# A change to a kernel

A Trainium2 kernel in Tile for eight cores. Each change is traced through the code before it is run; then its result is given, and at the end why.

## The inputs

From the reference program:

~~~python
kernel_name = 'mk_decoder_preln_d1_seqx_r4_6eade0'
~~~

The reference program's inputs, by name, type and shape, before any split over the cores:

~~~text
x: bfloat16 [8, 256, 256]
ctx_768: bfloat16 [8, 77, 192]
L0_attn_w_qkv: bfloat16 [768, 256]
L0_attn_w_proj: bfloat16 [256, 256]
L0_attn_b_proj: bfloat16 [256]
L0_attn_q_gamma: bfloat16 [16]
L0_attn_q_beta: bfloat16 [16]
L0_attn_k_gamma: bfloat16 [16]
L0_attn_k_beta: bfloat16 [16]
L0_xattn_Wq: bfloat16 [256, 256]
L0_xattn_bq: bfloat16 [256]
L0_xattn_Wk: bfloat16 [192, 256]
L0_xattn_bk: bfloat16 [256]
L0_xattn_Wv: bfloat16 [192, 256]
L0_xattn_bv: bfloat16 [256]
L0_xattn_W1: bfloat16 [256, 512]
L0_xattn_b1: bfloat16 [512]
L0_xattn_W2: bfloat16 [512, 256]
L0_xattn_b2: bfloat16 [256]
L0_ffn_wg: bfloat16 [8, 256]
L0_ffn_w1: bfloat16 [8, 512, 256]
L0_ffn_w3: bfloat16 [8, 512, 256]
L0_ffn_w2: bfloat16 [8, 256, 512]
~~~

## The kernel

This version passes the check below. Parts that the changes do not touch are left out, as marked.

~~~python
import numpy as np
import ml_dtypes
import concourse.bass as bass
from concourse import mybir
F32 = mybir.dt.float32
F16 = mybir.dt.float16
BF16 = mybir.dt.bfloat16
U16 = mybir.dt.uint16
U32 = mybir.dt.uint32
ACT = mybir.ActivationFunctionType
ALU = mybir.AluOpType
AX = mybir.AxisListType
RG = [list(range(8))]
def input_shard_spec():
    b3 = (("core_a", "core_b", "hbm"), None, None)
    return {
        "x": b3,
        "ctx_768": b3,
        "L0_ffn_w1": b3,
        "L0_ffn_w3": b3,
        "L0_ffn_w2": b3,
    }
def _consts():
    bf = ml_dtypes.bfloat16
    ident = np.eye(128, dtype=np.float32)
# ... lines 26 to 32 left out
    cosT = np.tile(np.cos(emb).T, (8, 1))
    sgn = np.where(np.arange(128) % 16 < 8, -1.0, 1.0)[:, None]
    sinT = np.tile(np.sin(emb).T, (8, 1)) * sgn
    def raw(a, dt):
        return np.ascontiguousarray(a.astype(dt)).view(np.uint16)
    c1 = np.concatenate([raw(ident, np.float16), raw(cmat, bf), raw(cmat @ swap, bf),
                         raw(ident, bf), raw(blk / 16.0, bf)], 1)
# ... lines 40 to 42 left out
    cf = np.concatenate([cf, np.tile(np.arange(8, dtype=np.float32), (128, 1))], 1)
    c2 = np.concatenate([raw(cf, np.float32), raw(cosT, np.float16), raw(sinT, np.float16)], 1)
    return c1, c2
def kernel(tc, ins, outs):
    nc = tc.nc
    V, S, P, G = nc.vector, nc.scalar, nc.tensor, nc.gpsimd
    out = outs[0]
    c1_np, c2_np = _consts()
    c1_d = nc.inline_tensor(c1_np, name="c1")
    c2_d = nc.inline_tensor(c2_np, name="c2")
    with tc.sbuf_pool(name="sb", bufs=1) as sb, \
            tc.sbuf_pool(name="wk", bufs=3) as wk, \
# ... lines 55 to 59 left out
        def T(shape, dt, name):
            return sb.tile(shape, dt, name=name)
        def W(shape, dt, name, bufs=None):
            return wk.tile(shape, dt, name=name, **({"bufs": bufs} if bufs else {}))
        def PA(dt=F32, n=512):
            return pa.tile([128, n], dt, name="pa_t")
        def PB(dt=F32, n=512, b=0):
            return (pb0, pb1, pb2)[b].tile([128, n], dt, name=f"pb{b}_t")
        x_sb = T([128, 2, 256], BF16, "x_sb")
        wqkv = T([128, 6, 256], BF16, "wqkv")
        c1 = T([128, 640], U16, "c1")
        c2 = T([128, 536], U16, "c2")
        vrow = T([14, 144], BF16, "vrow")
        w1n = T([128, 4, 256], BF16, "w1n")
# ... lines 74 to 78 left out
        wpj = T([128, 2, 256], BF16, "wpj")
        wqx = T([128, 2, 256], BF16, "wqx")
        wg_n = T([8, 256], BF16, "wg_n")
        W1 = T([128, 2, 512], BF16, "W1")
        W2 = T([128, 4, 256], BF16, "W2")
        bpj = T([128, 256], BF16, "bpj")
        b2b = T([128, 256], BF16, "b2b")
        wq_src = ins["L0_attn_w_qkv"][:, :].rearrange("(j p) c -> p j c", p=128)
        warm = T([128, 512], BF16, "warm")
        epsv = T([128, 3], F32, "epsv")
# ... lines 89 to 92 left out
        eps5, eps6, mhalf = epsv[:, 0:1], epsv[:, 1:2], epsv[:, 2:3]
        nc.sync.dma_start(out=x_sb[:], in_=ins["x"][0].rearrange("(t p) c -> p t c", p=128))
        S.dma_start(out=c1[:], in_=c1_d[:, :])
        nc.sync.dma_start(out=wqkv[:, 0:4, :], in_=wq_src[:, 0:4, :])
        for i, n in ((0, "q_gamma"), (2, "k_gamma"), (1, "q_beta"), (3, "k_beta")):
            src = ins["L0_attn_" + n][:]
            (nc.sync if i % 2 == 0 else G).dma_start(
                out=vrow[i:i + 1, :].rearrange("o (r d) -> o r d", r=9),
                in_=src.unsqueeze(0).unsqueeze(0).to_broadcast([1, 9, 16]))
        S.preload_act_table_set("natural_log_exp_and_others")
        nc.sync.dma_start(out=c2[:], in_=c2_d[:, :])
        nc.sync.dma_start(out=w1n[:], in_=ins["L0_ffn_w1"][0].rearrange("(t p) c -> p t c", p=128))
        nc.sync.dma_start(out=wqkv[:, 4:6, :], in_=wq_src[:, 4:6, :])
        nc.sync.dma_start(out=wpj[:], in_=ins["L0_attn_w_proj"][:].rearrange("(t p) c -> p t c", p=128))
        nc.sync.dma_start(out=w3n[:], in_=ins["L0_ffn_w3"][0].rearrange("(t p) c -> p t c", p=128))
        nc.sync.dma_start(out=ctx[:], in_=ins["ctx_768"][0])
        nc.sync.dma_start(out=wkx[:], in_=ins["L0_xattn_Wk"][:].rearrange("(t p) c -> p t c", p=96))
        nc.sync.dma_start(out=wvx[:], in_=ins["L0_xattn_Wv"][:].rearrange("(t p) c -> p t c", p=96))
        nc.sync.dma_start(out=vrow[4:6, 0:128], in_=ins["L0_xattn_bq"][:].rearrange("(j p) -> j p", p=128))
        nc.sync.dma_start(out=vrow[6:8, 0:128], in_=ins["L0_xattn_bk"][:].rearrange("(j p) -> j p", p=128))
        nc.sync.dma_start(out=vrow[8:10, 0:128], in_=ins["L0_xattn_bv"][:].rearrange("(j p) -> j p", p=128))
        nc.sync.dma_start(out=vrow[10:14, 0:128], in_=ins["L0_xattn_b1"][:].rearrange("(j p) -> j p", p=128))
        nc.sync.dma_start(out=w2n[:], in_=ins["L0_ffn_w2"][0].rearrange("(t p) c -> p t c", p=128))
        nc.sync.dma_start(out=bpj[:], in_=ins["L0_attn_b_proj"][:].unsqueeze(0).to_broadcast([128, 256]))
        nc.sync.dma_start(out=wqx[:], in_=ins["L0_xattn_Wq"][:].rearrange("(t p) c -> p t c", p=128))
        nc.sync.dma_start(out=W1[:], in_=ins["L0_xattn_W1"][:].rearrange("(t p) c -> p t c", p=128))
        nc.sync.dma_start(out=W2[:], in_=ins["L0_xattn_W2"][:].rearrange("(t p) c -> p t c", p=128))
        nc.sync.dma_start(out=b2b[:], in_=ins["L0_xattn_b2"][:].unsqueeze(0).to_broadcast([128, 256]))
        nc.sync.dma_start(out=wg_n[:], in_=ins["L0_ffn_wg"][:, :])
        pwarm = pf.tile([128, 512], F32, name="pwarm")
        def fill(k, n=256):
            for _ in range(k):
                P.matmul(pwarm[:, 0:n], lhsT=warm[:, 0:128], rhs=warm[:, 0:n], start=True, stop=True)
        fill(7, 512)
        idh = c1[:, 0:128].bitcast(F16)
        ccs = c1[:, 128:384].bitcast(BF16)
        idb = c1[:, 384:512].bitcast(BF16)
        bd = c1[:, 512:640].bitcast(BF16)
        cf = c2[:, 0:24].bitcast(F32)
        cosT = c2[:, 24:280].bitcast(F16)
        sinT = c2[:, 280:536].bitcast(F16)
        mE, mO = cf[:, 0:1], cf[:, 1:2]
        iota8 = cf[:, 4:12]
        vaug = T([128, 2, 16, 17], F16, "vaug")
        v2aug = T([77, 16, 17], F16, "v2aug")
        G.memset(vaug[:, :, :, 16:17], 1.0)
        G.memset(v2aug[:, :, 16:17], 1.0)
        D = {}
        nodes = {}
        LAG = 4.0
        NB = {"a": 4, 0: 1, 1: 1, 2: 1}
        def N(name, eng, dur, fn, deps=(), al=(), at=0.0, bias=0.0):
            assert name not in nodes, name
            nodes[name] = dict(eng=eng, dur=dur, fn=fn, deps=list(deps), al=list(al), at=at, bias=bias, n=len(nodes))
        xnT = T([128, 2, 256], F16, "xnT")
        mv1 = T([128, 2, 2], F32, "mv1")
# ... lines 149 to 152 left out
        for t in range(2):
            N(("st", t), "V", .335, lambda t=t: V.bn_stats(st1[:, t, :], x_sb[:, t, :]), at=11.02)
            N(("ag", t), "V", .075, lambda t=t: V.bn_aggr(mv1[:, t, :], st1[:, t, :]), [("st", t)])
            N(("ln1", t), "S", .188, lambda t=t: S.activation(lv1[:, t:t + 1], mv1[:, t, 1:2], ACT.Ln, bias=eps5),
              [("ag", t)])
            N(("ex1", t), "S", .1, lambda t=t: S.activation(rs1[:, t:t + 1], lv1[:, t:t + 1], ACT.Exp, scale=-0.5),
              [("ln1", t)])
            N(("xn1", t), "V", .256, lambda t=t: V.tensor_scalar(
                xn1[t][:], x_sb[:, t, :], mv1[:, t, 0:1], rs1[:, t:t + 1], ALU.subtract, ALU.mult), [("ex1", t)])
            def tr1(t=t):
                pt = D["xnp", t] = PB(F16, 256, t)
                for c in range(2):
                    P.transpose(pt[:, c * 128:(c + 1) * 128], xn1[t][:, c * 128:(c + 1) * 128], idh)
            N(("tr1", t), "P", .12, tr1, [("xn1", t)], al=[(t, [("xc", t)])], at=12.1)
            N(("xc", t), "V", .2, lambda t=t: V.tensor_copy(
                xnT[:, :, t * 128:(t + 1) * 128], D["xnp", t][:].rearrange("p (c t) -> p c t", c=2)), [("tr1", t)])
        wqkT = T([128, 2, 4, 256], F16, "wqkT")
        def wqk(jj, c):
            ps = D["wqk", jj, c] = PA()
            for n_, j in enumerate((jj, jj + 2)):
                P.matmul(ps[:, n_ * 256:(n_ + 1) * 256], lhsT=wqkv[:, j, c * 128:(c + 1) * 128], rhs=ccs,
                         start=True, stop=True)
        def wqk_ev(jj, c, eng):
            (S.copy if eng == "S" else V.tensor_copy)(
                wqkT[:, c, jj::2, :], D["wqk", jj, c][:].rearrange("p (n f) -> p n f", n=2))
        for jj in range(2):
            for c in range(2):
                N(("wqk", jj, c), "P", .23, lambda jj=jj, c=c: wqk(jj, c), at=12.48, al=[("a", [("wev", jj, c)])])
                N(("wev", jj, c), "S", .478, lambda jj=jj, c=c: wqk_ev(jj, c, "S"), [("wqk", jj, c)])
        vec = T([128, 18], F32, "vec")
# ... lines 183 to 185 left out
        def vecs():
            pvv = D["pvv"] = PB(BF16, 32, 2)
            P.transpose(pvv[:, 0:4], vrow[0:4, 0:128], idb[0:4, 0:4])
            P.transpose(pvv[:, 14:18], vrow[0:4, 8:136], idb[0:4, 0:4])
        def vecs_ev():
            V.tensor_copy(vec[:, 0:4], D["pvv"][:, 0:4])
            V.tensor_copy(vec[:, 14:18], D["pvv"][:, 14:18])
# ... lines 193 to 207 left out
        QEO = [T([128, 2, 2, 128], F16, f"qeo{j}") for j in range(2)]
        KT = [T([128, 512], F16, f"qr{j}") for j in range(2)]
        def qk_mm(j, n_):
            ps = PA()
            D["qk" if n_ == 0 else "qs", j] = ps
            for s_ in range(2):
                for c in range(2):
                    P.matmul(ps[:, s_ * 256:(s_ + 1) * 256],
                             lhsT=wqkT[:, c, s_ * 2 + j, n_ * 128:(n_ + 1) * 128], rhs=xnT[:, c, :],
                             start=(c == 0), stop=(c == 1))
        def q_sq(j):
            sq = D["sq", j] = W([128, 512], BF16, "sq")
            S.square(sq[:], D["qk", j][:])
        def q_var(j):
            var = D["var", j] = PB(b=j)
            P.matmul(var[:], lhsT=bd, rhs=D["sq", j][:], start=True, stop=True)
        def q_ln(j):
            lv = D["lv", j] = W([128, 512], F32, "lv")
            S.activation(lv[:], D["var", j][:], ACT.Ln, bias=eps6)
        def q_ex(j):
            rs = D["rs", j] = W([128, 512], F16, "rsq")
            S.activation(rs[:], D["lv", j][:], ACT.Exp, scale=-0.5)
        def q_b(j):
            qb = D["qb", j] = W([128, 512], F16, "qb")
            V.tensor_tensor(qb[:], D["qs", j][:], sg_[:].rearrange("p s q -> p (s q)"), ALU.mult)
        def q_a(j):
            qa = D["qa", j] = W([128, 512], F16, "qa")
            V.tensor_tensor(qa[:], D["qk", j][:], cg[:].rearrange("p s q -> p (s q)"), ALU.mult)
        def q_c(j):
            qc = D["qc", j] = W([128, 512], F16, "qc")
            V.tensor_tensor(qc[:], D["qa", j][:], D["qb", j][:], ALU.add)
        def q_d(j):
            qd = D["qd", j] = W([128, 512], F16, "qd")
            V.tensor_tensor(qd[:], D["qc", j][:], D["rs", j][:], ALU.mult)
        def q_r(j):
            V.tensor_tensor(KT[j][:], D["qd", j][:], bt[:].rearrange("p s q -> p (s q)"), ALU.add)
        def q_eo(j, eo):
            qrv = KT[j][:, 0:256].rearrange("p (t q) -> p t q", t=2)
            V.tensor_scalar(QEO[j][:, :, eo, :], qrv, (mE, mO)[eo], None, ALU.mult)
# ... lines 247 to 276 left out
        def own_ev(i, hf):
            o = hf * 512
            (S.copy if i == 0 else V.tensor_copy)(own[i][:, o:o + 512], D["own", i][:, o:o + 512])
        cc_box = []
        def bcast(i):
            if i == 0:
                cm = tc.collective(replica_groups=RG, shared_outs=[a[:] for a in allw], sems=3)
                cc_box.append(cm)
                cc_box.append(cm.__enter__())
            cc = cc_box[1]
            D["inc", i] = cc.remote_dma_broadcast_einops(allw[i][:], own[i][:], remote_sem=cc.sems[i],
                                                         repeat="R p f -> S p R f")
            if i == 2:
                for k in range(3):
                    cc.wait_inc(cc.sems[k], D["inc", k], acquire=[allw[k][:]])
                cc_box[0].__exit__(None, None, None)
# ... lines 293 to 302 left out
        def wv_T():
            pv = D["pv"] = PB(BF16, 512, 2)
            for c in range(2):
                for j in range(2):
                    P.transpose(pv[:, c * 256 + j * 128:c * 256 + (j + 1) * 128],
                                wqkv[:, 4 + j, c * 128:(c + 1) * 128], idb)
        def v_mm():
            pvt = D["v"] = PB(b=1)
            for t in range(2):
                for c in range(2):
                    P.matmul(pvt[:, t * 256:(t + 1) * 256], lhsT=xnT[:, c, t * 128:(t + 1) * 128], rhs=wvT[:, c, :],
                             start=(c == 0), stop=(c == 1))
# ... lines 315 to 320 left out
        PTs = [T([128, 2, 4, 2, 2, 128], BF16, f"PT{t}") for t in range(2)]
        def sscore(t, j, gp):
            scs = D["sc", t, j, gp] = [PA(), PA()]
            for kt in range(2):
                for gi in range(2):
                    g = gp * 2 + gi
                    P.matmul(scs[gi][:, kt * 256:(kt + 1) * 256],
                             lhsT=KT[j][32 * g:32 * g + 32, 256 + kt * 128:256 + (kt + 1) * 128],
                             rhs=QEO[j][32 * g:32 * g + 32, t, :, :], start=True, stop=True)
        def sexp(t, j, g):
            S.activation(PTs[t][:, j, g, :, :, :],
                         D["sc", t, j, g // 2][g % 2][:].rearrange("p (a b q) -> p a b q", a=2, b=2),
                         ACT.Exp, scale=0.25)
        SE, SC = [], []
# ... lines 335 to 346 left out
        yT = T([96, 2, 77], BF16, "yT")
        k2 = T([128, 2, 2, 77], F16, "k2")
        xb = T([128, 2, 256], F32, "xb")
        kb = T([128, 2, 2], F32, "kb")
        def vecs2():
            pvv2 = D["pvv2"] = PB(BF16, 32, 2)
            P.transpose(pvv2[:, 0:14], vrow[:, 0:128], idb[0:14, 0:14])
        def kb_prep():
            for eo, m in enumerate((mE, mO)):
                G.tensor_tensor(kb[:, :, eo], vec[:, 6:8], m.to_broadcast([128, 2]), ALU.mult)
        def wp_T():
            pw = D["wp"] = PB(BF16, 512, 1)
            for c in range(2):
                for j in range(2):
                    P.transpose(pw[:, c * 256 + j * 128:c * 256 + (j + 1) * 128],
                                wpj[:, j, c * 128:(c + 1) * 128], idb)
        def wg_T():
            pw = D["wg"] = PB(BF16, 512, 2)
            for c in range(2):
                P.transpose(pw[:, c * 8:c * 8 + 8], wg_n[:, c * 128:(c + 1) * 128], idb[0:8, 0:8])
        def y_T():
            pw = D["yp"] = PB(BF16, 512, 2)
            for c in range(2):
                P.transpose(pw[0:96, c * 80:c * 80 + 77], ctx[:, c * 96:(c + 1) * 96], idb[0:77, 0:77])
        def k2_mm():
            pk = D["pk"] = PB(b=2)
            for c in range(2):
                for t in range(2):
                    P.matmul(pk[:, c * 128:c * 128 + 77], lhsT=wkx[:, t, c * 128:(c + 1) * 128], rhs=yT[:, t, :],
                             start=(t == 0), stop=(t == 1))
        def k2_ev(eo):
            V.scalar_tensor_tensor(k2[:, :, eo, :], D["pk"][:, 0:256].rearrange("p (c f) -> p c f", c=2)[:, :, 0:77],
                                   (mE, mO)[eo], kb[:, :, eo].unsqueeze(2).to_broadcast([128, 2, 77]),
                                   ALU.mult, ALU.add)
        def v2_mm():
            pv2 = D["pv2"] = PB(b=2)
            for t in range(2):
                P.matmul(pv2[0:77, 0:256], lhsT=yT[:, t, :], rhs=wvx[:, t, :], start=(t == 0), stop=(t == 1))
        for t in range(2):
            N(("xb", t), "G", .623, lambda t=t: G.tensor_tensor(xb[:, t, :], x_sb[:, t, :], bpj[:], ALU.add), at=19.0)
        N("vec2", "P", .06, vecs2, at=17.6, al=[(2, ["vec2E"])])
        N("vec2E", "V", .075, lambda: V.tensor_copy(vec[:, 4:14], D["pvv2"][:, 4:14]), ["vec2"])
        N("kb", "G", .3, kb_prep, ["vec2E"])
        N("wpT", "P", .26, wp_T, ["vmm"], at=15.0, al=[(1, ["wpE"])])
        N("wpE", "V", .33, lambda: V.tensor_copy(wpT[:], D["wp"][:].rearrange("p (c f) -> p c f", c=2)), ["wpT"])
        N("wgT", "P", .06, wg_T, at=20.9, al=[(2, ["wgE"])])
        N("wgE", "V", .07, lambda: V.tensor_copy(wgT[:], D["wg"][:, 0:16].rearrange("p (c f) -> p c f", c=2)), ["wgT"])
        N("yT", "P", .12, y_T, at=16.0, al=[(2, ["yE"])])
        N("yE", "V", .145, lambda: V.tensor_copy(
            yT[:], D["yp"][0:96, 0:160].rearrange("p (c f) -> p c f", c=2)[:, :, 0:77]), ["yT"])
        N("k2", "P", .16, k2_mm, ["yE", "vec2E"], at=16.3, al=[(2, [("k2E", 0), ("k2E", 1)])])
        for eo in range(2):
            N(("k2E", eo), "V", .25, lambda eo=eo: k2_ev(eo), ["k2", "kb"])
        N("v2", "P", .26, v2_mm, ["yE"], at=16.6, al=[(2, ["v2E"])])
        N("v2E", "V", .331, lambda: V.tensor_copy(
            v2aug[:, :, 0:16], D["pv2"][0:77, 0:256].rearrange("p (h d) -> p h d", h=16)), ["v2"])
        def rstd(var, tag, act):
            rs = W([128, 1], F32, "rs_" + tag)
            if act:
                lv = W([128, 1], F32, "lv_" + tag)
                S.activation(lv[:], var, ACT.Ln, bias=eps5)
                S.activation(rs[:], lv[:], ACT.Exp, scale=-0.5)
            else:
                ve = W([128, 1], F32, "ve_" + tag)
                V.tensor_scalar(ve[:], var, 1e-5, None, ALU.add)
                G.tensor_tensor(rs[:], ve[:], mhalf, ALU.pow)
            return rs
        def chain(t, act2, act3):
            E = {}
            PT = PTs[t]
            P2 = T([77, 4, 2, 2, 128], BF16, f"P2_{t}")
            x1t = T([128, 256], F32, f"x1_{t}")
            x1bt = T([128, 256], F32, f"x1b_{t}")
            x2t = T([128, 256], F32, f"x2_{t}")
            xT2 = T([128, 2, 128], F16, f"xn2T{t}")
            q2t = T([128, 2, 128], F16, f"q2_{t}")
            x3t = T([128, 2, 128], F16, f"xn3T{t}")
            D["x2", t], D["x3", t] = x2t, x3t
            def av(g):
                if g == 0:
                    E["po"] = PB(b=t)
                po, j = E["po"], g // 4
                for h in range(2 * g, 2 * g + 2):
                    for kt in range(2):
                        P.matmul(po[:, h * 17:(h + 1) * 17], lhsT=PT[:, j, (h % 8) // 2, kt, h % 2, :],
                                 rhs=vaug[:, kt, h, :], start=(kt == 0), stop=(kt == 1))
            def recip(tag):
                pov = E["po"][:, 0:272].rearrange("p (h d) -> p h d", h=16)
                rec = E["rec"] = W([128, 16], F32, "rec" + tag)
                V.reciprocal(rec[:].unsqueeze(2), pov[:, :, 16:17])
            def norm(tag):
                pov = E["po"][:, 0:272].rearrange("p (h d) -> p h d", h=16)
                rec = E["rec"]
                on = W([128, 16, 16], F16, "on" + tag)
                V.tensor_tensor(on[:], pov[:, :, 0:16], rec[:].unsqueeze(2).to_broadcast([128, 16, 16]), ALU.mult)
                E["tr"] = on[:].rearrange("p h d -> p (h d)")
            def tr():
                pt = E["pt"] = PB(F16, 256, t)
                for c in range(2):
                    P.transpose(pt[:, c * 128:(c + 1) * 128], E["tr"][:, c * 128:(c + 1) * 128], idh)
            def cp(dst):
                V.tensor_copy(dst[:], E["pt"][:].rearrange("p (c t) -> p c t", c=2))
            def o_cp():
                E["oT"] = W([128, 2, 128], F16, "oTs")
                cp(E["oT"])
            def proj():
                pp = E["pp"] = PB(b=t)
                for c in range(2):
                    P.matmul(pp[:, 0:256], lhsT=E["oT"][:, c, :], rhs=wpT[:, c, :], start=(c == 0), stop=(c == 1))
            def stats(xt, tag):
                st = W([128, 6], F32, "st_" + tag)
                V.bn_stats(st[:], xt[:])
                mv = E["mv"] = W([128, 2], F32, "mv_" + tag)
                V.bn_aggr(mv[:], st[:])
            def x1():
                V.tensor_tensor(x1t[:], E["pp"][:, 0:256], xb[:, t, :], ALU.add)
            def r2():
                E["rs"] = rstd(E["mv"][:, 1:2], "l2", act2)
            def x1bias():
                G.tensor_tensor(x1bt[:], x1t[:], b2b[:], ALU.add)
            def xn(xt, tag):
                x = W([128, 256], F16, "xn" + tag)
                V.tensor_scalar(x[:], xt[:], E["mv"][:, 0:1], E["rs"][:], ALU.subtract, ALU.mult)
                E["tr"] = x[:]
            def q2():
                pq = E["pq"] = [PB(b=t), PA()]
                for c2 in range(2):
                    for c in range(2):
                        P.matmul(pq[c2][:, 0:128], lhsT=wqx[:, c, c2 * 128:(c2 + 1) * 128],
                                 rhs=xT2[:, c, :], start=(c == 0), stop=(c == 1))
            def q2ev0():
                V.tensor_scalar(q2t[:, 0, :], E["pq"][0][:, 0:128], vec[:, 4:5], None, ALU.add)
            def q2ev1():
                S.activation(q2t[:, 1, :], E["pq"][1][:, 0:128], ACT.Identity, bias=vec[:, 5:6])
            def xsc(gp):
                scs = E["xs", gp] = [PA(), PA()]
                for c in range(2):
                    for eo in range(2):
                        o = (c * 2 + eo) * 128
                        for gi in range(2):
                            g = gp * 2 + gi
                            P.matmul(scs[gi][0:77, o:o + 128], lhsT=k2[32 * g:32 * g + 32, c, eo, :],
                                     rhs=q2t[32 * g:32 * g + 32, c, :], start=True, stop=True)
            def xexp(g):
                S.activation(P2[:, g, :, :, :],
                             E["xs", g // 2][g % 2][0:77, :].rearrange("p (a b q) -> p a b q", a=2, b=2),
                             ACT.Exp, scale=0.25)
            def xav(g):
                if g == 0:
                    E["po"] = PB(b=t)
                for c in range(2):
                    for eo in range(2):
                        h = c * 8 + g * 2 + eo
                        P.matmul(E["po"][:, h * 17:(h + 1) * 17], lhsT=P2[:, g, c, eo, :],
                                 rhs=v2aug[:, h, :], start=True, stop=True)
            def o2ev():
                E["oT"] = W([128, 2, 128], F16, "oTx")
                for c in range(2):
                    V.tensor_scalar(E["oT"][:, c, :], E["pt"][:, c * 128:(c + 1) * 128], vec[:, 8 + c:9 + c], None, ALU.add)
            def ff1():
                ph = E["ph"] = [PB(b=t), PA()]
                for i in range(4):
                    for c in range(2):
                        P.matmul(ph[i % 2][:, (i // 2) * 128:(i // 2 + 1) * 128], lhsT=W1[:, c, i * 128:(i + 1) * 128],
                                 rhs=E["oT"][:, c, :], start=(c == 0), stop=(c == 1))
            E["hT"] = T([128, 4, 128], F16, f"hT{t}")
            def relu(i):
                hT = E["hT"]
                src = E["ph"][i % 2][:, (i // 2) * 128:(i // 2 + 1) * 128]
                if i % 2 == 0:
                    V.tensor_scalar(hT[:, i, :], src, vec[:, 10 + i:11 + i], 0.0, ALU.add, ALU.max)
                else:
                    S.activation(hT[:, i, :], src, ACT.Relu, bias=vec[:, 10 + i:11 + i])
            def ff2():
                py = E["py"] = PB(b=t)
                for i in range(4):
                    P.matmul(py[:, 0:256], lhsT=E["hT"][:, i, :], rhs=W2[:, i, :], start=(i == 0), stop=(i == 3))
            def x2():
                V.tensor_tensor(x2t[:], E["py"][:, 0:256], x1bt[:], ALU.add)
            def r3():
                E["rs"] = rstd(E["mv"][:, 1:2], "l3", act3)
            def noop():
                pass
            def rlog():
                pl = E["pl"] = PB(b=t)
                for c in range(2):
                    P.matmul(pl[:, 0:8], lhsT=x3t[:, c, :], rhs=wgT[:, c, :], start=(c == 0), stop=(c == 1))
            def route():
                lg = W([128, 8], F32, "lg")
                V.tensor_copy(lg[:], E["pl"][:, 0:8])
                m8 = W([128, 8], F32, "m8")
                V.max(m8[:], lg[:])
                ix = W([128, 8], U32, "ix")
                V.max_index(ix[:], m8[:], lg[:])
                ixf = E["ixf"] = W([128, 2], F32, "ixf")
                V.tensor_copy(ixf[:], ix[:, 0:2])
                dl = E["dl"] = W([128, 1], F32, "dl")
                V.tensor_tensor(dl[:], m8[:, 0:1], m8[:, 1:2], ALU.subtract)
            def tanh():
                th = E["th"] = W([128, 1], F32, "th")
                S.activation(th[:], E["dl"][:], ACT.Tanh, scale=0.5)
            def route2():
                w12 = W([128, 2], F32, "w12")
                th, ixf = E["th"], E["ixf"]
                V.tensor_scalar(w12[:, 0:1], th[:], 0.5, 0.5, ALU.mult, ALU.add)
                V.tensor_scalar(w12[:, 1:2], th[:], -0.5, 0.5, ALU.mult, ALU.add)
                e1 = W([128, 8], F32, "e1")
                e2 = W([128, 8], F32, "e2")
                V.tensor_scalar(e1[:], iota8, ixf[:, 0:1], w12[:, 0:1], ALU.is_equal, ALU.mult)
                V.tensor_scalar(e2[:], iota8, ixf[:, 1:2], w12[:, 1:2], ALU.is_equal, ALU.mult)
                we = D["we", t] = T([128, 8], F32, f"we{t}")
                V.tensor_tensor(we[:], e1[:], e2[:], ALU.add)
            c = lambda n: ("c", n, t)
            def K(n, eng, dur, fn, deps, al=(), **kw):
                N(c(n), eng, dur, fn, deps, al, **kw)
            for g in range(8):
                K(("av", g), "P", .105, lambda g=g: av(g),
                  [("se", t, g // 4, g % 4), ("vE", g // 4)] + ([c(("av", g - 1))] if g else [("vE", 1)]),
                  [(t, [c("rec"), c("norm")])] if g == 0 else [])
            K("rec", "V", .165, lambda: recip("s"), [c(("av", 7))])
            K("norm", "V", .335, lambda: norm("s"), [c("rec")])
            K("tr", "P", .13, tr, [c("norm")], [(t, [c("ocp")])])
            K("ocp", "V", .198, o_cp, [c("tr")])
            K("proj", "P", .26, proj, [c("ocp"), "wpE"], [(t, [c("x1")])])
            K("x1", "V", .335, x1, [c("proj"), ("xb", t)])
            K("st2", "V", .42, lambda: stats(x1t, "l2"), [c("x1")])
            K("x1b", "G", .62, x1bias, [c("x1")], at=20.6)
            K("r2", "S", .3, r2, [c("st2")])
            K("xn2", "V", .323, lambda: xn(x1t, "2"), [c("r2")])
            K("tr2", "P", .13, tr, [c("xn2")], [(t, [c("cp2")])])
            K("cp2", "V", .198, lambda: cp(xT2), [c("tr2")])
            K("q2", "P", .25, q2, [c("cp2"), "vec2E"], [(t, [c("q2v")]), ("a", [c("q2s")])], at=19.0)
            K("q2v", "V", .19, q2ev0, [c("q2")])
            K("q2s", "S", .251, q2ev1, [c("q2")])
            for gp in range(2):
                K(("xs", gp), "P", .32, lambda gp=gp: xsc(gp), [c("q2v"), c("q2s"), ("k2E", 0), ("k2E", 1)] + ([c(("xs", 0))] if gp else []),
                  [("a", [c(("xe", gp * 2 + gi))]) for gi in range(2)])
                for gi in range(2):
                    K(("xe", gp * 2 + gi), "S", .478, lambda g=gp * 2 + gi: xexp(g), [c(("xs", gp))] + ([c(("xe", gp * 2 + gi - 1))] if gp + gi else []))
            for g in range(4):
                K(("xav", g), "P", .105, lambda g=g: xav(g), [c(("xe", g)), "v2E"] + ([c(("xav", g - 1))] if g else []),
                  [(t, [c("recx"), c("normx")])] if g == 0 else [])
            K("recx", "V", .165, lambda: recip("x"), [c(("xav", 3))])
            K("normx", "V", .335, lambda: norm("x"), [c("recx")])
            K("trx", "P", .13, tr, [c("normx")], [(t, [c("o2")])])
            K("o2", "V", .39, o2ev, [c("trx")])
            K("ff1", "P", .53, ff1, [c("o2")], [(t, [c(("rl", 0)), c(("rl", 2))]), ("a", [c(("rl", 1)), c(("rl", 3))])])
            for i in range(4):
                K(("rl", i), "VS"[i % 2], .258, lambda i=i: relu(i), [c("ff1")])
            K("ff2", "P", .53, ff2, [c(("rl", i)) for i in range(4)], [(t, [c("x2")])], at=20.6)
            K("x2", "V", .335, x2, [c("ff2"), c("x1b")])
            K("st3", "V", .42, lambda: stats(x2t, "l3"), [c("x2")])
            K("r3", "S" if act3 else "G", .3 if act3 else .6, r3, [c("st3")])
            K("xn3", "V", .323, lambda: xn(x2t, "3"), [c("r3")])
            K("tr3", "P", .13, tr, [c("xn3")], [(t, [c("cp3")])])
            K("cp3", "V", .198, lambda: cp(x3t), [c("tr3")], bias=0 if t else LAG)
            K("rlog", "P", .04, rlog, [c("cp3"), "wgE"], [(t, [c("route")])])
            K("route", "V", .95, route, [c("rlog")])
            K("tanh", "S", .1, tanh, [c("route"), "tbl"])
            K("we", "V", .9, route2, [c("tanh")])
        N("tbl", "S", 1.283, lambda: S.preload_act_table_set("silu_and_others"), [("c", ("xe", 3), 1), ("c", "r3", 0)])
        chain(0, True, True)
        chain(1, True, False)
        w1v = allw[0][:].rearrange("p e (c i) -> p e c i", c=2)
        w3v = allw[1][:].rearrange("p e (c i) -> p e c i", c=2)
        w2v = allw[2][:].rearrange("p e (i h) -> p e i h", i=4)
        fin = T([128, 2, 8, 256], BF16, "fin")
        def m_h(t, e, q):
            wv_ = (w1v, w3v)[q // 2]
            if q % 2 == 0:
                D["hh", t, e, q // 2] = PA()
            ps = D["hh", t, e, q // 2]
            for i in (0, 1) if q % 2 == 0 else (2, 3):
                for c in range(2):
                    P.matmul(ps[:, i * 128:(i + 1) * 128], lhsT=wv_[:, e, c, i * 128:(i + 1) * 128],
                             rhs=D["x3", t][:, c, :], start=(c == 0), stop=(c == 1))
        def m_silu(t, e):
            sg = D["sg", t, e] = W([128, 512], BF16, "sg", 6)
            S.activation(sg[:], D["hh", t, e, 0][:], ACT.Silu)
        def m_gate(t, e):
            gg = D["gg", t, e] = W([128, 512], BF16, "gg", 6)
            V.tensor_tensor(gg[:], D["hh", t, e, 1][:], D["sg", t, e][:], ALU.mult)
        def m_y(t, e):
            py = D["my", t, e] = PB(b=0 if e % 2 == 0 else 2)
            gg = D["gg", t, e]
            for i in range(4):
                P.matmul(py[:, 0:256], lhsT=gg[:, i * 128:(i + 1) * 128], rhs=w2v[:, e, i, :],
                         start=(i == 0), stop=(i == 3))
        def m_acc(t, e):
            na = W([128, 256], F32, f"acc{t}") if e < 7 else T([128, 256], BF16, f"fo{t}")
            src = D["x2", t] if e == 0 else D["acc", t]
            V.scalar_tensor_tensor(na[:], D["my", t, e][:, 0:256], D["we", t][:, e:e + 1], src[:], ALU.mult, ALU.add)
            D["acc", t] = na
        def fin_bc(t):
            with tc.collective(replica_groups=RG, shared_outs=[fin[:, t]], sems=1) as cc:
                inc = cc.remote_dma_broadcast_einops(fin[:, t], D["acc", t][:], remote_sem=cc.sems[0],
                                                     repeat="R p f -> S p R f")
                cc.wait_inc(cc.sems[0], inc, acquire=[fin[:, t]])
            nc.sync.dma_start(out=out[:, t * 128:(t + 1) * 128, :].rearrange("b p c -> p b c"), in_=fin[:, t])
        for t in range(2):
            for e in range(8):
                m = lambda n, t=t, e=e: (n, t, e)
                n_ = t * 8 + e
                pe = [("h", (n_ - 1) // 8, (n_ - 1) % 8, 3)] if n_ else []
                pe += [("y", (n_ - 2) // 8, (n_ - 2) % 8)] if n_ > 1 else []
                late = -LAG if (t, e) == (0, 7) else 0
                for q in range(4):
                    N(("h", t, e, q), "P", .27, lambda t=t, e=e, q=q: m_h(t, e, q),
                      [("c", "cp3", t), ("arr", q // 2), ("c", ("xs", 1), 1)] + (pe if q == 0 else [("h", t, e, q - 1)]),
                      [("a", [m("silu" if q == 0 else "gate")])] if q % 2 == 0 else [], bias=late if q == 3 else 0)
                N(m("silu"), "S", .478, lambda t=t, e=e: m_silu(t, e), [("h", t, e, 1), "tbl"])
                N(m("gate"), "V", .602, lambda t=t, e=e: m_gate(t, e), [m("silu"), ("h", t, e, 3)])
                N(m("y"), "P", .54, lambda t=t, e=e: m_y(t, e), [m("gate"), ("arr", 2), ("c", "rlog", t)],
                  [(0 if e % 2 == 0 else 2, [m("acc")])], bias=-LAG if t == 0 and e > 5 else 0)
                N(m("acc"), "V", .396, lambda t=t, e=e: m_acc(t, e),
                  [m("y"), ("c", "we", t)] + ([m("acc", t, e - 1)] if e else []))
            N(("fin", t), "G", 3.0, lambda t=t: fin_bc(t), [("acc", t, 7)])
        names = list(nodes)
        succ = {n: [] for n in names}
        for n in names:
            for d in nodes[n]["deps"]:
                succ[d].append(n)
        prio = {}
        def rank(n):
            if n not in prio:
                prio[n] = nodes[n]["dur"] + .12 + max([rank(m_) for m_ in succ[n]], default=0.0) + nodes[n]["bias"]
            return prio[n]
        for n in names:
            rank(n)
        end_, start_, hist = {}, {}, {p: [] for p in NB}
        free = {}
        order = []
        def est(n):
            nd = nodes[n]
            t0 = nd["at"]
            for d in nd["deps"]:
                if d not in end_:
                    return None
                t0 = max(t0, end_[d] + ({"V": .13, "S": .02}.get(nd["eng"], .0) if nodes[d]["eng"] == nd["eng"] else .16))
            used = {}
            for p, _ in nd["al"]:
                k = len(hist[p]) + used.get(p, 0) - NB[p]
                used[p] = used.get(p, 0) + 1
                if k >= 0:
                    for u in hist[p][k]:
                        if u not in end_:
                            return None
                        t0 = max(t0, end_[u] + .1)
            return max(t0, free.get(nd["eng"], 0.0))
        left = list(names)
        while left:
            cand = [(est(n), n) for n in left]
            cand = [(t0, -prio[n], nodes[n]["n"], n) for t0, n in cand if t0 is not None]
            t0, _, _, n = min(cand)
            nd = nodes[n]
            if True:
                better = [c_ for c_ in cand if nodes[c_[3]]["eng"] == nd["eng"] and c_[0] < t0 + min(.25, max(nd["dur"] - .1, .01))]
                t0, _, _, n = min(better, key=lambda c_: (c_[1], c_[2]))
                nd = nodes[n]
            start_[n], end_[n] = t0, t0 + nd["dur"] * (1.9 if nd["eng"] == "P" and t0 < 13.6 else 1.0)
            free[nd["eng"]] = end_[n]
            for p, us in nd["al"]:
                hist[p].append(us)
            order.append(n)
            left.remove(n)
        order.sort(key=lambda n: start_[n])
        with tc.manual_schedule():
            TICK, FULL = 3.413, 10.23
            CO = {"av": 68, "xav": 68, "xs": 256, "sc": 256, "wqk": 512, "tr1": 256, "tr": 256, "tr2": 256, "trx": 256,
                  "tr3": 256, "qk": 1024, "qs": 1024, "var": 512, "ownT": 1024, "wvT": 512, "wpT": 512, "vmm": 1024,
                  "v2": 512, "k2": 308, "proj": 512, "q2": 512, "ff1": 1024, "ff2": 1024, "h": 512, "y": 1024, "yT": 150}
            def cols(n):
                kind = n if isinstance(n, str) else n[0] if n[0] != "c" else n[1] if isinstance(n[1], str) else n[1][0]
                return CO.get(kind, 20)
            pe = [n for n in order if nodes[n]["eng"] == "P"]
            real, room, fills = {}, {}, {}
            prev = 12.6
            for n in pe:
                k = int((start_[n] - FULL) // TICK)
                real[k] = real.get(k, 0) + cols(n)
                gap = start_[n] - prev
                if gap > .18 and prev > 12.6:
                    room.setdefault(int((prev - FULL) // TICK), []).append([int((gap - .07) / .11), n])
                prev = max(end_[n], 12.6)
            for k, gaps in room.items():
                need = -(-((3700 if k < 4 else 4700) - real.get(k, 0)) // 256)
                total = sum(g_ for g_, _ in gaps)
                for g_, n in sorted(gaps, key=lambda z: z[0]):
                    if need <= 0:
                        break
                    fills[n] = min(g_, -(-need * g_ // total))
                    need, total = need - fills[n], total - g_
            for n in order:
                nd = nodes[n]
                if n in fills:
                    k = fills[n]
                    fill(k)
                if nd["fn"]:
                    nd["fn"]()
        D["order"] = [(n, start_[n], end_[n]) for n in order]
~~~

## The check

Each version is built for the chip and then run in the instruction-level simulator with its race detector on. The run must end, and the outputs must be finite and agree with the reference within bounds. A version can fail by a data race, a semaphore race, a deadlock, NaN or inf, wrong values, a read of memory that it has not written, or a refusal by the build. The simulator fills memory that was never written with NaN and refuses most reads of bytes that still belong to an earlier tile. Tile gives a tile its slot at its first write; tiles of one tag take their slots in the order in which the code first writes them, while other ready work may be reordered; a deadlock over slots is found when the kernel is built.

## Change 1, to the kernel above

~~~diff
--- before.py
+++ after.py
@@ -7,6 +7,7 @@
 BF16 = mybir.dt.bfloat16
 U16 = mybir.dt.uint16
 U32 = mybir.dt.uint32
+I32 = mybir.dt.int32
 ACT = mybir.ActivationFunctionType
 ALU = mybir.AluOpType
 AX = mybir.AxisListType
@@ -119,6 +120,8 @@
         nc.sync.dma_start(out=W2[:], in_=ins["L0_xattn_W2"][:].rearrange("(t p) c -> p t c", p=128))
         nc.sync.dma_start(out=b2b[:], in_=ins["L0_xattn_b2"][:].unsqueeze(0).to_broadcast([128, 256]))
         nc.sync.dma_start(out=wg_n[:], in_=ins["L0_ffn_wg"][:, :])
+        bqr = T([1, 2, 128], BF16, "bqr")
+        nc.sync.dma_start(out=bqr[:], in_=ins["L0_xattn_bq"][:].rearrange("(o j p) -> o j p", o=1, j=2))
         pwarm = pf.tile([128, 512], F32, name="pwarm")
         def fill(k, n=256):
             for _ in range(k):
@@ -400,6 +403,119 @@
         N("v2", "P", .26, v2_mm, ["yE"], at=16.6, al=[(2, ["v2E"])])
         N("v2E", "V", .331, lambda: V.tensor_copy(
             v2aug[:, :, 0:16], D["pv2"][0:77, 0:256].rearrange("p (h d) -> p h d", h=16)), ["v2"])
+        SELF_MAX, CROSS_MAX = 75.0, 75.0
+        sqg = [T([128, 512], BF16, f"sqg{j}") for j in range(2)]
+        head_cols = bd[:, ::16]
+        flg = T([1, 2], I32, "flg")
+        gmx = T([128, 2], BF16, "gmx")
+        gms = T([128, 2, 128], BF16, "gms")
+        gtm = T([128, 2, 2, 77], BF16, "gtm")
+        gxm = T([77, 1], BF16, "gxm")
+        bqs = T([1, 2, 128], BF16, "bqs")
+        def g_norm():
+            ps = D["gn"] = PB(b=2)
+            for j in range(2):
+                for ch in range(4):
+                    o = (ch // 2) * 32 + (ch % 2) * 16 + j * 8
+                    P.matmul(ps[:, o:o + 8], lhsT=sqg[j][:, ch * 128:(ch + 1) * 128], rhs=head_cols,
+                             start=True, stop=True)
+        def g_row():
+            ps = D["gr"] = PB(BF16, 512, 2)
+            for i in range(2):
+                P.transpose(ps[0:1, i * 128:(i + 1) * 128], gmx[:, i:i + 1], idb)
+        def g_flag():
+            m2 = W([1, 2], F32, "gm2")
+            V.tensor_reduce(m2[:], D["gr"][0:1, 0:256].rearrange("p (a b) -> p a b", a=2), AX.X, ALU.max)
+            pr = W([1, 1], F32, "gpr")
+            V.tensor_tensor(pr[:], m2[:, 0:1], m2[:, 1:2], ALU.mult)
+            V.tensor_scalar(flg[:, 0:1], pr[:], 0.98 * (SELF_MAX * 4 / 16) ** 2, None, ALU.is_le)
+        for j in range(2):
+            N(("sqg", j), "G", 1.24, lambda j=j: G.tensor_tensor(sqg[j][:], KT[j][:], KT[j][:], ALU.mult), [("qr", j)])
+        N("gnorm", "P", .2, g_norm, [("sqg", 0), ("sqg", 1)], al=[(2, ["gmax"])])
+        N("gmax", "V", .15, lambda: V.tensor_reduce(
+            gmx[:], D["gn"][:, 0:64].rearrange("p (a b) -> p a b", a=2), AX.X, ALU.max), ["gnorm"])
+        N("grow", "P", .06, g_row, ["gmax"], al=[(2, ["gflag"])])
+        N("gflag", "V", .6, g_flag, ["grow"])
+        def g_gram():
+            ps = D["gg"] = PB(b=2)
+            for c2 in range(2):
+                for c in range(2):
+                    w = wqx[:, c, c2 * 128:(c2 + 1) * 128]
+                    P.matmul(ps[:, c2 * 128:(c2 + 1) * 128], lhsT=w, rhs=w, start=(c == 0), stop=False)
+                P.matmul(ps[:, c2 * 128:(c2 + 1) * 128], lhsT=bqr[:, c2, :], rhs=bqs[:, c2, :], start=False, stop=True)
+        def g_u():
+            ps = D["gu"] = PB(b=2)
+            for c2 in range(2):
+                P.matmul(ps[:, c2 * 154:(c2 + 1) * 154], lhsT=gms[:, c2, :], rhs=k2[:, c2, :, :], start=True, stop=True)
+        def g_val():
+            ps = D["gv"] = PB(b=2)
+            for c2 in range(2):
+                for eo in range(2):
+                    P.matmul(ps[0:77, c2 * 8:(c2 + 1) * 8], lhsT=gtm[:, c2, eo, :], rhs=head_cols,
+                             start=(eo == 0), stop=(eo == 1))
+        def g_xrow():
+            ps = D["gxr"] = PB(BF16, 512, 2)
+            P.transpose(ps[0:1, 0:77], gxm[:], idb[0:77, 0:77])
+        def g_xflag():
+            m1 = W([1, 1], F32, "gm1")
+            V.tensor_reduce(m1[:], D["gxr"][0:1, 0:77], AX.X, ALU.max)
+            V.tensor_scalar(flg[:, 1:2], m1[:], 0.96 * (CROSS_MAX / (4 * 2 ** .5 * 16)) ** 2, None, ALU.is_le)
+        N("bqs", "G", .15, lambda: G.tensor_scalar(bqs[:], bqr[:], 1.0 / 256.0, None, ALU.mult), at=21.3)
+        N("ggram", "P", .42, g_gram, ["bqs"], at=20.0, al=[(2, ["gms"])])
+        N("gms", "V", .33, lambda: V.tensor_tensor(
+            gms[:], D["gg"][:, 0:256].rearrange("p (c f) -> p c f", c=2),
+            bd.unsqueeze(1).to_broadcast([128, 2, 128]), ALU.mult), ["ggram"])
+        N("gu", "P", .2, g_u, ["gms", ("k2E", 0), ("k2E", 1)], al=[(2, ["gtm"])])
+        N("gtm", "V", .38, lambda: V.tensor_tensor(
+            gtm[:], D["gu"][:, 0:308].rearrange("p (c e k) -> p c e k", c=2, e=2), k2[:], ALU.mult), ["gu"])
+        N("gval", "P", .1, g_val, ["gtm"], al=[(2, ["gxm"])])
+        N("gxm", "V", .1, lambda: V.tensor_reduce(gxm[:], D["gv"][0:77, 0:16], AX.X, ALU.max), ["gval"])
+        N("gxrow", "P", .06, g_xrow, ["gxm"], al=[(2, ["gxflag"])])
+        N("gxflag", "V", .3, g_xflag, ["gxrow"])
+        ENG3 = [mybir.EngineType.PE, mybir.EngineType.DVE, mybir.EngineType.Activation]
+        def guarded(k, body):
+            fv = nc.values_load(flg[0:1, k:k + 1], engines=ENG3, min_val=0, max_val=1,
+                                skip_runtime_bounds_check_because="the flag is the result of a comparison, 0 or 1")
+            with tc.If(fv == 0):
+                body()
+        def self_fix(t, po):
+            PT = PTs[t]
+            for j in range(2):
+                for g in range(4):
+                    r = slice(32 * g, 32 * g + 32)
+                    ps = PB(b=2)
+                    for eo in range(2):
+                        P.matmul(ps[:, eo * 256:(eo + 1) * 256], lhsT=QEO[j][r, t, eo, :], rhs=KT[j][r, 256:512],
+                                 start=True, stop=True)
+                    soft = soft_rows(ps[:].rearrange("p (e k) -> p e k", e=2), 256)
+                    pt = PB(BF16, 512, 2)
+                    for kt in range(2):
+                        for eo in range(2):
+                            o = (kt * 2 + eo) * 128
+                            P.transpose(pt[:, o:o + 128], soft[:, eo, kt * 128:(kt + 1) * 128], idb)
+                    V.tensor_copy(PT[:, j, g, :, :, :], pt[:].rearrange("p (a b q) -> p a b q", a=2, b=2))
+        def cross_fix(P2, q2t):
+            for c in range(2):
+                for g in range(4):
+                    r = slice(32 * g, 32 * g + 32)
+                    ps = PB(b=2)
+                    for eo in range(2):
+                        P.matmul(ps[:, eo * 77:(eo + 1) * 77], lhsT=q2t[r, c, :], rhs=k2[r, c, eo, :],
+                                 start=True, stop=True)
+                    soft = soft_rows(ps[:, 0:154].rearrange("p (e k) -> p e k", e=2), 77)
+                    pt = PB(BF16, 512, 2)
+                    for eo in range(2):
+                        P.transpose(pt[0:77, eo * 128:(eo + 1) * 128], soft[:, eo, 0:77], idb)
+                    V.tensor_copy(P2[:, g, c, :, :], pt[0:77, 0:256].rearrange("p (b q) -> p b q", b=2))
+        def soft_rows(sc, n):
+            mx = W([128, 2], F32, "fmx")
+            V.tensor_reduce(mx[:], sc, AX.X, ALU.max)
+            nm = W([128, 2], F32, "fnm")
+            V.tensor_scalar(nm[:], mx[:], -0.25, None, ALU.mult)
+            soft = W([128, 2, 256], BF16, "fsoft")
+            for eo in range(2):
+                S.activation(soft[:, eo, 0:n], sc[:, eo, :], ACT.Exp, bias=nm[:, eo:eo + 1], scale=0.25)
+            return soft
         def rstd(var, tag, act):
             rs = W([128, 1], F32, "rs_" + tag)
             if act:
@@ -422,8 +538,8 @@
             q2t = T([128, 2, 128], F16, f"q2_{t}")
             x3t = T([128, 2, 128], F16, f"xn3T{t}")
             D["x2", t], D["x3", t] = x2t, x3t
-            def av(g):
-                if g == 0:
+            def av(g, redo=False):
+                if g == 0 and not redo:
                     E["po"] = PB(b=t)
                 po, j = E["po"], g // 4
                 for h in range(2 * g, 2 * g + 2):
@@ -491,8 +607,8 @@
                 S.activation(P2[:, g, :, :, :],
                              E["xs", g // 2][g % 2][0:77, :].rearrange("p (a b q) -> p a b q", a=2, b=2),
                              ACT.Exp, scale=0.25)
-            def xav(g):
-                if g == 0:
+            def xav(g, redo=False):
+                if g == 0 and not redo:
                     E["po"] = PB(b=t)
                 for c in range(2):
                     for eo in range(2):
@@ -563,7 +679,16 @@
                 K(("av", g), "P", .105, lambda g=g: av(g),
                   [("se", t, g // 4, g % 4), ("vE", g // 4)] + ([c(("av", g - 1))] if g else [("vE", 1)]),
                   [(t, [c("rec"), c("norm")])] if g == 0 else [])
-            K("rec", "V", .165, lambda: recip("s"), [c(("av", 7))])
+            def fix_self():
+                self_fix(t, E["po"])
+                for g in range(8):
+                    av(g, True)
+            def fix_cross():
+                cross_fix(P2, q2t)
+                for g in range(4):
+                    xav(g, True)
+            K("ifs", "PSV", .4, lambda: guarded(0, fix_self), [c(("av", 7)), "gflag"], [(2, [c("ifs")])])
+            K("rec", "V", .165, lambda: recip("s"), [c("ifs")])
             K("norm", "V", .335, lambda: norm("s"), [c("rec")])
             K("tr", "P", .13, tr, [c("norm")], [(t, [c("ocp")])])
             K("ocp", "V", .198, o_cp, [c("tr")])
@@ -586,7 +711,8 @@
             for g in range(4):
                 K(("xav", g), "P", .105, lambda g=g: xav(g), [c(("xe", g)), "v2E"] + ([c(("xav", g - 1))] if g else []),
                   [(t, [c("recx"), c("normx")])] if g == 0 else [])
-            K("recx", "V", .165, lambda: recip("x"), [c(("xav", 3))])
+            K("ifx", "PSV", .4, lambda: guarded(1, fix_cross), [c(("xav", 3)), "gxflag"], [(2, [c("ifx")])])
+            K("recx", "V", .165, lambda: recip("x"), [c("ifx")])
             K("normx", "V", .335, lambda: norm("x"), [c("recx")])
             K("trx", "P", .13, tr, [c("normx")], [(t, [c("o2")])])
             K("o2", "V", .39, o2ev, [c("trx")])
@@ -676,6 +802,8 @@
         end_, start_, hist = {}, {}, {p: [] for p in NB}
         free = {}
         order = []
+        def engs(nd):
+            return nd["eng"] if nd["eng"] == "PSV" else [nd["eng"]]
         def est(n):
             nd = nodes[n]
             t0 = nd["at"]
@@ -692,7 +820,7 @@
                         if u not in end_:
                             return None
                         t0 = max(t0, end_[u] + .1)
-            return max(t0, free.get(nd["eng"], 0.0))
+            return max([t0] + [free.get(e_, 0.0) for e_ in engs(nd)])
         left = list(names)
         while left:
             cand = [(est(n), n) for n in left]
@@ -700,11 +828,12 @@
             t0, _, _, n = min(cand)
             nd = nodes[n]
             if True:
-                better = [c_ for c_ in cand if nodes[c_[3]]["eng"] == nd["eng"] and c_[0] < t0 + min(.25, max(nd["dur"] - .1, .01))]
+                better = [c_ for c_ in cand if set(engs(nodes[c_[3]])) & set(engs(nd)) and c_[0] < t0 + min(.25, max(nd["dur"] - .1, .01))]
                 t0, _, _, n = min(better, key=lambda c_: (c_[1], c_[2]))
                 nd = nodes[n]
             start_[n], end_[n] = t0, t0 + nd["dur"] * (1.9 if nd["eng"] == "P" and t0 < 13.6 else 1.0)
-            free[nd["eng"]] = end_[n]
+            for e_ in engs(nd):
+                free[e_] = end_[n]
             for p, us in nd["al"]:
                 hist[p].append(us)
             order.append(n)
@@ -718,7 +847,7 @@
             def cols(n):
                 kind = n if isinstance(n, str) else n[0] if n[0] != "c" else n[1] if isinstance(n[1], str) else n[1][0]
                 return CO.get(kind, 20)
-            pe = [n for n in order if nodes[n]["eng"] == "P"]
+            pe = [n for n in order if nodes[n]["eng"] in ("P", "PSV")]
             real, room, fills = {}, {}, {}
             prev = 12.6
             for n in pe:
~~~

### Trace

1. The diff in order, by line.
 - `I32` is added.
 - `bqr` [1,2,128] BF16 gets a load on the sync queue.
 - New `sb` tiles: `sqg0/1`, `flg` [1,2] int32, `gmx`, `gms`, `gtm`, `gxm`, `bqs`.
 - New nodes: a self bound (`sqg`, `gnorm`, `gmax`, `grow`, `gflag`) and a cross bound (`bqs`, `ggram`, `gms`, `gu`, `gtm`, `gval`, `gxm`, `gxrow`, `gxflag`). All use tag `pb2_t`.
 - `guarded` loads a flag and opens `tc.If`. `self_fix` and `cross_fix` redo the scores with the row maximum subtracted (tags `fmx`, `fnm`, `fsoft`, `pb2_t`).
 - `av`/`xav` gain `redo`. Nodes `ifs`/`ifx` on "PSV" precede `rec`/`recx`.
 - The planner handles a node on three engines.

2. Self bound, first trip. `g_norm` with j=0, ch=0 writes columns 0:8, j=1 ch=0 writes 8:16, ch=1 writes 16:32, ch=2 starts at 32, and the last trip (j=1, ch=3) writes 56:64. All 64 columns that `gmax` reads are written. Each matmul is alone with `start=True`, so clearing the bank's bits harms no open group. The PSUM page of the Trainium skill says only bits are cleared, not data, so earlier columns stay. Closed.

3. `head_cols = bd[:, ::16]` gives [128,8], one column per 16-wide head, with weight 1/16. q and k products are thus |q|²|k|²/256, and the limit is (75·4/16)² with 0.98 margin. That equals the condition |q||k|/4 ≤ 75. The formula holds.

4. `g_row` transposes [128,1] columns to row 0, columns 0:128 and 128:256, BF16 into BF16. `g_flag` reduces [1,2,128] to [1,2], multiplies, compares, and writes int32 0 or 1. `gmx` is BF16, but the reduction is a maximum, so no sum is accumulated in low precision. Is a BF16 output of a maximum refused? The Trainium skill does not say; a small risk remains.

5. Cross bound. `g_gram` for c2=0: c=0 starts, c=1 continues, the K=1 product of `bqr` and `bqs` ends it. Then c2=1 starts and clears the bits of a finished group. Both operands are BF16. `bqs` is `bqr`/256, written by GpSimd from SBUF to SBUF, and `ggram` depends on it. Legal and ordered.

6. `g_u` takes `gms` BF16 with `k2` F16. Is the mix legal? The matmul in `av`, itself unchanged, multiplies BF16 `PT` by F16 `vaug` on the same unit, and both types are two bytes wide. Output is 2·154 = 308 fp32, 1232 bytes, inside one bank. `gtm` reads all 308 as [128,2,2,77] with `k2[:]`, so one PSUM input only. `g_val` accumulates eo 0 then 1 into 0:8, then 8:16; the second start clears a finished group. `gxm` reads 0:16, all written.

7. Its limit: `bd` enters twice, giving kᵀGk/256. The query bound is 16√2 in norm, so the limit is (75/(4√2·16))², as written with 0.96. The 77-column transpose is odd; the PSUM page says a last slot without a partner is paired with zero, which touches column 77, and nobody reads that. Closed.

8. Who writes `flg` before each load? Column 0 by `gflag`, a dependency of `ifs`; column 1 by `gxflag`, a dependency of `ifx`. Since both are issued earlier in the order, Tile sees the writes before the loads and orders them. No unwritten read.

9. Does the plan lock up over `pb2_t`, with `NB[2]` = 1? Each new holder (`gnorm`, `grow`, `ggram`, `gu`, `gval`, `gxrow`) is released by one vector node whose other inputs were ready already. `gtm` needs `k2`, and `gu` already required both `k2E`. `ifs`/`ifx` release themselves.

10. Later holders of that tag are `y` for odd e. `("y",0,1)` waits for its `acc`, which needs `we` of t=0, hence `tbl`, hence `xe` 3 of t=1. That comes after `ifs` of t=1, but `h` already depends on `("xs",1)` of t=1, so `ifs` is past. `ifx` of t=0 precedes `r3` of t=0, which precedes `tbl`. `ifx` of t=1 is needed by none of the accumulators of t=0. No cycle.

11. Planner: `engs` returns the string "PSV", iterated as P, S, V; `free` is set for all three, and `est` takes the maximum. Starts stay monotonic per engine, and `est` puts each start after `end_[d]` of every dependency, so sorting by start keeps dependencies. `better` tests an intersection of sets, and its choices all have computed estimates. Closed.

12. Inside the branch: `ps` (F32, 2 KiB) is read by the maximum and two exponentials, then `pt` takes the same slot. With one slot, `pt`'s first write waits for those reads, and `soft` is in SBUF by then, so no holder waits on itself. The next trip's `ps` waits for `tensor_copy` of `pt`. Only P, S, V work there, the engines of `ENG3`. `fmx`, `fnm`, `fsoft` have three slots and no reader outside the trip.

13. Layouts: `pt` column (kt·2+eo)·128 matches `PT[:, j, g, kt, eo, :]`; the cross case matches `P2[:, g, c, eo, :]`. Redone `av`/`xav` start their groups with `start=True` into the same `po`, before `rec`. A common row factor cancels against the ones column.

14. Activation tables: `ifx` of t=1 can follow `tbl`, and its branch holds Exp. The ScalarE page says a pass puts a load before every activation that needs one. This costs time rather than values.

15. Is an `If` between `bcast(0)` and `bcast(2)`, while that collective is open, or under `manual_schedule`, refused? The Trainium skill does not say so for an open collective, and the `bcast` nodes' lines are left out. Name ("qr", j) is also in left-out lines. New SBUF is under 10 KiB per partition; the total cannot be formed from the print.

16. Weighing: nothing traced gives a certain fault. The riskiest new access is the load of `flg` on three engines before the branch, closed by the dependencies on `gflag` and `gxflag`. With moderate scores the branch is skipped, leaving the passing computation; if taken, it yields the same quotient. A pass is expected, with a builder refusal around the conditional block as the main remaining danger.

Verdict before the run: it passes the check (chance of passing: 69 in 100).

### Result

The version passed the check.

## Why change 1 passed

A near version deadlocked:

~~~text
concourse.bass_interp.DeadlockException: Deadlock detected!
Tile pb2_t_1048 (needed by I-1047, BassTileConditionalBlock from kernel.py::479) is waiting for a slot of tag 'pb2_t' (without tag= or offset=, a tile's tag is its name) of pool 'pb2' (bufs=1); all of that tag's slots are held by pb2_t_1035.
If the tiles on a line above must be live at the same time, raise bufs= for their tag or give some of them another tag.
Core 0, ins I-1177, InstReciprocal from kernel.py::552 deadlocked waiting for instruction I-1174, InstMatmult from kernel.py::616 to complete in instruction I-1177
[cut]
~~~

From that version to this one:

~~~diff
--- before.py
+++ after.py
@@ -688,5 +688,5 @@
                 for g in range(4):
                     xav(g, True)
-            K("ifs", "PSV", .4, lambda: guarded(0, fix_self), [c(("av", 7)), "gflag"])
+            K("ifs", "PSV", .4, lambda: guarded(0, fix_self), [c(("av", 7)), "gflag"], [(2, [c("ifs")])])
             K("rec", "V", .165, lambda: recip("s"), [c("ifs")])
             K("norm", "V", .335, lambda: norm("s"), [c("rec")])
@@ -712,5 +712,5 @@
                 K(("xav", g), "P", .105, lambda g=g: xav(g), [c(("xe", g)), "v2E"] + ([c(("xav", g - 1))] if g else []),
                   [(t, [c("recx"), c("normx")])] if g == 0 else [])
-            K("ifx", "PSV", .4, lambda: guarded(1, fix_cross), [c(("xav", 3)), "gxflag"])
+            K("ifx", "PSV", .4, lambda: guarded(1, fix_cross), [c(("xav", 3)), "gxflag"], [(2, [c("ifx")])])
             K("recx", "V", .165, lambda: recip("x"), [c("ifx")])
             K("normx", "V", .335, lambda: norm("x"), [c("recx")])
~~~

The easiest place to break is the single slot of `pb2_t` (`NB` gives pool 2 one buffer). The `If` is one scheduling unit that needs that slot for `ps = PB(b=2)`, and it occupies P, S and V, whose nodes are emitted in planner order under `tc.manual_schedule()`.

What keeps it right is `[(2, [c("ifs")])]` and `[(2, [c("ifx")])]`. With them `est` looks up the previous holder in `hist`, returns `None` while its reader is unplaced, and otherwise applies `t0 = max(t0, end_[u] + .1)`. So each `If` is ordered after the reader that frees the slot. `hist[p].append(us)` then makes the next holder start after the `If`.

The near version differs in just these two arguments. Without them the planner did not know that the `If` uses pool 2 and could put it between a holder and its reader. Its message fits: the conditional block I-1047 needs pb2_t_1048 while pb2_t_1035 holds the only slot of `pb2` (bufs=1). Likely 1035's reader stood behind the block in the order; the message does not name which node wrote 1035, and line 479 is the `tc.If` that all four blocks (`ifs` and `ifx`, for each t) share. Its last line points to an `ifx`: by the diff's line numbers, 552 is `V.reciprocal` in `recip` and 616 is the `P.matmul` in `xav`. The rule comes from the code and the message.

On a chip. No chip run of this version is shown, and a pass in the simulator leaves that open.

The trace in hindsight. The forecast was right. Steps 9 and 12 decided it: `pb2_t` holders are each released, and inside the branch `ps` and `pt` can share one slot. One statement is too wide: step 1 says of the new nodes that "All use tag `pb2_t`", but `sqg` and `bqs` run on GpSimd from SBUF to SBUF and use no PSUM. Nothing later rests on it, since step 9 lists the right holders. But step 9's "release themselves" leaves out the main use of the new `al` entries: in `est` they place each `If` after the previous holder's reader. Step 11 checks the three engines without naming that test.

The pass settles the doubts of steps 4 and 15 for the build and simulator: the BF16 maximum and a conditional block in this schedule are accepted. No print shows that a branch was taken, so the redo path of steps 12 to 14 remains not run as far as shown. Step 15's remarks on `bcast` and ("qr", j) touch left-out lines.

To carry over. When a node that a hand-made planner orders gains a conditional body that allocates from a one-slot pool, check that the node declares that pool to the planner, so that the previous tile's reader is ordered before the block and the next holder after it.
